# Attention block: lower K copy moved from ScalarE to a DMA, output-projection steps spread over both heads of a pair, and the second shift moved by one step

A Trainium2 kernel in raw Bass, reviewed for correctness before it was run.

## The reference

~~~python
import numpy as np
import jax
import jax.numpy as jnp
def _softmax(x, axis=-1):
    return jax.nn.softmax(x, axis=axis)
def _gelu(x):
    return jax.nn.gelu(x, approximate=True)
def _silu(x):
    return jax.nn.silu(x)
def _sigmoid(x):
    return jax.nn.sigmoid(x)
def _layernorm(x, axis=-1, eps=1e-5):
    m = jnp.mean(x, axis=axis, keepdims=True)
    v = jnp.var(x, axis=axis, keepdims=True)
    return (x - m) / jnp.sqrt(v + eps)
def _scatter_add(tgt, idx, src, axis=0):
    return tgt.at[idx].add(src)
def _segment_sum(src, seg, n):
    return jax.ops.segment_sum(src, seg, n)
kernel_name = 'mk_conv_seq_d2_conv_nchw512_606141'
def setup_inputs(seed: int = 0):
    np.random.seed(seed)
    _w = jnp.asarray
    def _rec_inputs():
        import jax
        import jax.numpy as jnp
        _gk = jax.random.key(seed)
        x = 7.22e-05 + 1 * jax.random.normal(jax.random.fold_in(_gk, 1), (16, 512, 32, 32), jnp.float32)
        return x
    x = _rec_inputs()
    def _L0_conv_setup():
        import jax, jax.numpy as jnp
        import numpy as np
        N_HEADS = 8
        D_K = 64
        SCALE = D_K ** (-0.5)
        key = jax.random.key(seed)
        k1, k2, k3, k4, k5 = jax.random.split(key, 5)
        C = 512
        inner = N_HEADS * D_K
        return {'x': jax.random.normal(k1, (16, C, 32, 32), dtype=jnp.float32), 'W_qkv': jax.random.normal(k2, (C, 3 * inner), dtype=jnp.float32) * C ** (-0.5), 'b_qkv': jax.random.normal(k3, (3 * inner,), dtype=jnp.float32) * 0.02, 'W_out': jax.random.normal(k4, (inner, C), dtype=jnp.float32) * inner ** (-0.5), 'b_out': jax.random.normal(k5, (C,), dtype=jnp.float32) * 0.02}
    _L0_conv_all = _L0_conv_setup()
    _L0_conv_in = {k: v for k, v in _L0_conv_all.items() if k in ('W_qkv', 'b_qkv', 'W_out', 'b_out', )}
    del _L0_conv_all
    def _L1_conv_setup():
        import jax, jax.numpy as jnp
        import numpy as np
        BN_EPS = 1e-05
        def relu6(v):
            return jnp.clip(v, 0.0, 6.0)
        key = jax.random.key(seed)
        ks = jax.random.split(key, 7)
        C, R = (512, 128)
        B, H, W = (8, 128, 128)
        x = jax.random.normal(ks[0], (B, C, H, W), dtype=jnp.float32)
        w_guide = jax.random.normal(ks[1], (R, C), dtype=jnp.float32) * (1.0 / np.sqrt(C))
        w_fuse = jax.random.normal(ks[2], (C, R), dtype=jnp.float32) * (1.0 / np.sqrt(R))
        bn_gamma = jax.random.normal(ks[3], (C,), dtype=jnp.float32) * 0.1 + 1.0
        bn_beta = jax.random.normal(ks[4], (C,), dtype=jnp.float32) * 0.1
        bn_mean = jax.random.normal(ks[5], (C,), dtype=jnp.float32) * 0.1
        bn_var = jax.random.uniform(ks[6], (C,), dtype=jnp.float32, minval=0.5, maxval=1.5)
        return {'x': x, 'w_guide': w_guide, 'w_fuse': w_fuse, 'bn_gamma': bn_gamma, 'bn_beta': bn_beta, 'bn_mean': bn_mean, 'bn_var': bn_var}
    _L1_conv_all = _L1_conv_setup()
    _L1_conv_in = {k: v for k, v in _L1_conv_all.items() if k in ('w_guide', 'w_fuse', 'bn_gamma', 'bn_beta', 'bn_mean', 'bn_var', )}
    del _L1_conv_all
    return {
        "x": x,
        "L0_conv_W_qkv": _L0_conv_in["W_qkv"],
        "L0_conv_b_qkv": _L0_conv_in["b_qkv"],
        "L0_conv_W_out": _L0_conv_in["W_out"],
        "L0_conv_b_out": _L0_conv_in["b_out"],
        "L1_conv_w_guide": _L1_conv_in["w_guide"],
        "L1_conv_w_fuse": _L1_conv_in["w_fuse"],
        "L1_conv_bn_gamma": _L1_conv_in["bn_gamma"],
        "L1_conv_bn_beta": _L1_conv_in["bn_beta"],
        "L1_conv_bn_mean": _L1_conv_in["bn_mean"],
        "L1_conv_bn_var": _L1_conv_in["bn_var"],
    }
def reference(x, L0_conv_W_qkv, L0_conv_b_qkv, L0_conv_W_out, L0_conv_b_out, L1_conv_w_guide, L1_conv_w_fuse, L1_conv_bn_gamma, L1_conv_bn_beta, L1_conv_bn_mean, L1_conv_bn_var):
    import jax
    import jax.numpy as jnp
    def _L0_conv_ref(x, W_qkv, b_qkv, W_out, b_out):
        import jax, jax.numpy as jnp
        import numpy as np
        N_HEADS = 8
        D_K = 64
        SCALE = D_K ** (-0.5)
        B, C, H, W = x.shape
        N = H * W
        xt = x.reshape(B, C, N).transpose(0, 2, 1)
        qkv = (xt @ W_qkv + b_qkv).reshape(B, N, N_HEADS, 3 * D_K)
        q, k, v = jnp.split(qkv, 3, axis=-1)
        attn = jnp.einsum('bihd,bjhd->bhij', q, k) * SCALE
        attn = jax.nn.softmax(attn, axis=-1)
        res = jnp.einsum('bhij,bjhd->bihd', attn, v).reshape(B, N, N_HEADS * D_K)
        res = res @ W_out + b_out + xt
        return res.transpose(0, 2, 1).reshape(B, C, H, W)
    def _L1_conv_ref(x, w_guide, w_fuse, bn_gamma, bn_beta, bn_mean, bn_var):
        import jax, jax.numpy as jnp
        import numpy as np
        BN_EPS = 1e-05
        def relu6(v):
            return jnp.clip(v, 0.0, 6.0)
        y = jnp.mean(x, axis=(2, 3))
        y = relu6(jnp.einsum('rc,bc->br', w_guide, y))
        y = jnp.einsum('cr,br->bc', w_fuse, y)
        inv_std = jax.lax.rsqrt(bn_var + BN_EPS)
        y = relu6((y - bn_mean) * inv_std * bn_gamma + bn_beta)
        return x + y[:, :, None, None]
    def _gn(v, G=32, eps=1e-5):
        B_, C_, H_, W_ = v.shape
        g = v.reshape(B_, G, C_ // G, H_, W_)
        m = jnp.mean(g, axis=(2, 3, 4), keepdims=True)
        s = jnp.var(g, axis=(2, 3, 4), keepdims=True)
        return ((g - m) / jnp.sqrt(s + eps)).reshape(v.shape)
    def _ln_c(v, eps=1e-6):
        m = jnp.mean(v, axis=1, keepdims=True)
        s = jnp.var(v, axis=1, keepdims=True)
        return (v - m) / jnp.sqrt(s + eps)
    def _ln_t(v, eps=1e-5):
        m = jnp.mean(v, axis=-1, keepdims=True)
        s = jnp.var(v, axis=-1, keepdims=True)
        return (v - m) / jnp.sqrt(s + eps)
    def _to_tokens(v):
        B_, C_, H_, W_ = v.shape
        return v.reshape(B_, C_, H_ * W_).transpose(0, 2, 1)
    def _from_tokens(t, like):
        B_, C_, H_, W_ = like.shape
        return t.transpose(0, 2, 1).reshape(B_, C_, H_, W_)
    x = _L0_conv_ref(x, L0_conv_W_qkv, L0_conv_b_qkv, L0_conv_W_out, L0_conv_b_out)
    x = _L1_conv_ref(x, L1_conv_w_guide, L1_conv_w_fuse, L1_conv_bn_gamma, L1_conv_bn_beta, L1_conv_bn_mean, L1_conv_bn_var)
    return x
_drawn_inputs = setup_inputs
def setup_inputs(seed=0):
    import zlib
    import numpy as np
    out = dict(_drawn_inputs(seed))
    spreads = {}
    factors = {'L1_conv_bn_gamma': 7.99, 'L1_conv_bn_var': 4.537}
    for name, (base, spread) in spreads.items():
        noise = np.random.default_rng([zlib.crc32(name.encode()), seed]).standard_normal(out[name].shape)
        drawn = base * np.exp(spread * noise) if base else spread * noise
        out[name] = jnp.asarray(drawn.astype(out[name].dtype))
    for name, factor in factors.items():
        out[name] = (out[name] * factor).astype(out[name].dtype)
    return out
~~~

## The kernel before

This version passed the check below.

Parts that the change does not touch are left out, as marked.

~~~python
from contextlib import ExitStack
import concourse.bass as bass
from concourse import mybir
P = 128
F32 = mybir.dt.float32
F32R = mybir.dt.float32r
ALU = mybir.AluOpType
ACT = mybir.ActivationFunctionType
AX_X = mybir.AxisListType.X
BATCH, C, TOK = 16, 512, 1024
HEADS, DK, RED = 8, 64, 128
CK = C // P
HALF = TOK // 2
KT = TOK // P
PAIRS = HEADS // 2
UNITS = 2 * KT
STEPS = HEADS * UNITS
QKV = 3 * DK
VW = DK + 1
LAG = 3
SCORE_BANKS, HI_BUFS, LO_BUFS, RAW_BUFS = 3, 4, 3, 3
SCALE = DK ** -0.5
BN_EPS = 1e-5
QK_AT = {0: 0, 3: 1}
MAX_ORDER = [(4 * half + qt, kh) for half in range(2) for kh in range(2) for qt in range(4)]
MAX_FROM = 3
MAX_LATE = MAX_FROM + len(MAX_ORDER) - UNITS
SHIFT1_AT, SHIFT0_AT = 4, 12
OUT_AT = {6: (0, 0), 7: (0, 1), 8: (0, 2), 9: (0, 3), 12: (1, 0), 13: (1, 1), 14: (1, 2), 15: (1, 3)}
POOL_LO = (4, 7, 10, 13)
DEN_AT, RCP_AT, NORM_AT, RES_AT = (11, 3), (13, 5), (0, 8), (1, 9)
X_AT = {6: (5, 8, 11, 14), 7: (1, 4, 7, 10)}
SEAM = [("qk", 0), ("v", 0), ("qk", 1), ("v", 1), ("out", 0, 0), ("v", 2), ("max", 0), ("out", 0, 1), ("max", 1),
        ("v", 3), ("max", 2), ("out", 0, 2), ("max", 3), ("out", 0, 3), ("v", 4), ("max", 4), ("max", 5),
        ("out", 1, 0), ("v", 5), ("max", 6), ("out", 1, 1), ("max", 7), ("out", 1, 2), ("v", 6), ("out", 1, 3),
        ("max", 8), ("max", 9), ("gate1",), ("max", 10), ("max", 11), ("gate2",), ("shift",), ("v", 7), ("max", 12)]
def seam(ends, begins):
    return [i for i in SEAM if (ends if i[0] in ("out", "gate1", "gate2") else begins)]
def beside(h, u):
    items = []
    if u in QK_AT and h + 1 < HEADS:
        items.append(("qk", h + 1, QK_AT[u]))
    if u == SHIFT1_AT:
        items.append(("shift", h, 1))
    if u in OUT_AT and h % 2 == 0 and h > 0:
        items.append(("out", h // 2 - 1, *OUT_AT[u]))
    if u < MAX_LATE:
        items.append(("max", h, u + UNITS - MAX_FROM))
    if u >= MAX_FROM and h + 1 < HEADS:
        items.append(("max", h + 1, u - MAX_FROM))
    if u == SHIFT0_AT and h + 1 < HEADS:
        items.append(("shift", h + 1, 0))
    return items
def lo_done(g):
    pool = g % UNITS in POOL_LO
    return pool, sum((i % UNITS in POOL_LO) == pool for i in range(g + 1))
LO_POOL = HEADS * len(POOL_LO)
LO_DVE = STEPS - LO_POOL
def attention_block_kernel(nc, x, w_qkv, b_qkv, w_out, b_out, w_guide, w_fuse, gamma, beta, mean, var, out):
    x_v = x.rearrange("b (k p) h w -> b p k (h w)", p=P)
    out_v = out.rearrange("b (k p) h w -> b p k (h w)", p=P)
    wq_v = w_qkv.rearrange("(k p) n -> p k n", p=P)
    with ExitStack() as ctx:
        def sb(name, shape, dt=F32):
            return ctx.enter_context(nc.sbuf_tensor(name, shape, dt))
        def sem(name):
            return ctx.enter_context(nc.semaphore(name))
        wqkv_hi = sb("wqkv_hi", [P, CK, 3 * C], F32R)
        wqkv_lo = sb("wqkv_lo", [P, CK, 3 * C], F32R)
        wout_hi = sb("wout_hi", [P, PAIRS, C], F32R)
        wout_lo = sb("wout_lo", [P, PAIRS, C], F32R)
        x_hi = sb("x_hi", [P, CK, TOK], F32R)
        x_lo = sb("x_lo", [P, CK, TOK], F32R)
        x_raw = sb("x_raw", [P, HALF])
        v_hi = sb("v_hi", [P, KT, HEADS * VW], F32R)
        v_lo = sb("v_lo", [P, KT, HEADS * VW], F32R)
        q_both = sb("q_both", [P, 2, TOK], F32R)
        k_twice = sb("k_twice", [P, 2, TOK], F32R)
        k_low = sb("k_low", [P, 2, TOK], F32R)
        q_shift = sb("q_shift", [P, 2, HALF], F32R)
# ... lines 81 to 95 left out
        fuse_t = sb("fuse_t", [P, C])
        b_qk = sb("b_qk", [P, HEADS])
        b_v = sb("b_v", [P, PAIRS])
        b_res = sb("b_res", [P, CK])
# ... lines 100 to 107 left out
        rcp_dram = nc.dram_tensor("rcp_dram", [2, HALF], F32, kind="Internal").ap()
        ps_s = ctx.enter_context(nc.psum_tensor("ps_s", [P, SCORE_BANKS, HALF], F32))
        ps_o = ctx.enter_context(nc.psum_tensor("ps_o", [P, 2, HALF], F32))
        ps_m = ctx.enter_context(nc.psum_tensor("ps_m", [P, 2, HALF], F32))
        ps_p = ctx.enter_context(nc.psum_tensor("ps_p", [P, HALF], F32))
# ... lines 113 to 133 left out
        pv_ps = sem("pv_ps")
        out_ps = sem("out_ps")
        gate1_ps = sem("gate1_ps")
        gate2_ps = sem("gate2_ps")
        qk_hi_done = sem("qk_hi_done")
        v_hi_done = sem("v_hi_done")
        top_row_done = sem("top_row_done")
        p_hi_done = sem("p_hi_done")
        p_raw_done = sem("p_raw_done")
        den_done = sem("den_done")
        res_hi_done = sem("res_hi_done")
        y_done = sem("y_done")
        qk_lo_done = sem("qk_lo_done")
        v_lo_done = sem("v_lo_done")
        max_done = sem("max_done")
        top_done = sem("top_done")
        p_lo_dve = sem("p_lo_dve")
        rcp_done = sem("rcp_done")
        norm_done = sem("norm_done")
        out_done = sem("out_done")
        avg_done = sem("avg_done")
        y1_done = sem("y1_done")
        y2_done = sem("y2_done")
        gate_chain = sem("gate_chain")
        p_lo_pool = sem("p_lo_pool")
        res_lo_done = sem("res_lo_done")
        shift_in = [sem("shift_in0"), sem("shift_in1")]
        den_spread = sem("den_spread")
        rcp_out = sem("rcp_out")
        rcp_in = sem("rcp_in")
        stored = sem("stored")
        half_cols = [slice(0, HALF), slice(HALF, TOK)]
        def rows(h):
            return slice(DK * (h % 2), DK * (h % 2) + DK)
        def last(n, m=1):
            return lambda b, i: b * (n * m) + (i + 1) * m
        n_qk = n_shift = n_head_half = last(2 * HEADS)
        n_pair_half = last(2 * PAIRS)
        n_v = last(KT)
        n_max = last(HEADS * 2 * KT)
        n_top = last(2 * HEADS)
        n_step = last(STEPS)
        n_out = last(PAIRS * 2 * CK)
        n_one = last(1)
        n_x = last(2 * CK)
        n_x_dma = last(2 * CK, 16)
        n_shift_dma = last(HEADS, 32)
        n_head_half_dma = last(2 * HEADS, 16)
        out_i = lambda p, half, m: (p * 2 + half) * CK + m
        block = ctx.enter_context(nc.Block())
        @block.sync
        def _(sp):
            flat = acc[:].rearrange("p k n -> p (k n)")
            def load_first_x(j):
                if j:
                    sp.wait_ge(x_lo_done, j)
                sp.dma_start(x_raw[:, :], x_v[0][:, j // 2, half_cols[j % 2]]).then_inc(x_loaded, 16)
            for part in range(2):
                if part:
                    sp.wait_ge(w_lo_done, 1)
                sp.dma_start(flat[:, 0:2 * 3 * C].rearrange("p (k n) -> p k n", k=2),
                             wq_v[:, 2 * part:2 * part + 2, :]).then_inc(w_loaded, 16)
                load_first_x(part)
                if part == 0:
                    sp.dma_start(bn[:, 0, :], gamma.rearrange("(k p) -> p k", p=P),
                                 allow_slow_non_contiguous=True).then_inc(vec_loaded, 16)
                    sp.dma_start(bn[:, 1, :], beta.rearrange("(k p) -> p k", p=P),
                                 allow_slow_non_contiguous=True).then_inc(vec_loaded, 16)
                    sp.dma_start(bn[:, 2, :], mean.rearrange("(k p) -> p k", p=P),
                                 allow_slow_non_contiguous=True).then_inc(vec_loaded, 16)
                    sp.dma_start(bn[:, 3, :], var.rearrange("(k p) -> p k", p=P),
                                 allow_slow_non_contiguous=True).then_inc(vec_loaded, 16)
                    sp.dma_start(tmp[:, 3, :], b_out.rearrange("(k p) -> p k", p=P),
                                 allow_slow_non_contiguous=True).then_inc(vec_loaded, 16)
                    sp.dma_start(b_qk[:, :], b_qkv.rearrange("(h j) -> j h", j=QKV)[0:P, :],
                                 allow_slow_non_contiguous=True).then_inc(vec_loaded, 16)
                    by_pair = b_qkv.rearrange("(q t j) -> t j q", t=2, j=QKV)
                    for t in range(2):
                        sp.dma_start(b_v[rows(t), :], by_pair[t, P:QKV, :],
                                 allow_slow_non_contiguous=True).then_inc(vec_loaded, 16)
            sp.wait_ge(w_lo_done, 2)
            sp.dma_start(flat[:, 0:PAIRS * C].rearrange("p (q n) -> p q n", q=PAIRS),
                         w_out.rearrange("(q p) n -> p q n", p=P)).then_inc(w_loaded, 16)
            sp.dma_start(flat[:, 2048:2560], w_guide).then_inc(w_loaded, 16)
            sp.dma_start(flat[:, 2560:3072].rearrange("p (k r) -> p k r", k=CK),
                         w_fuse.rearrange("(k p) r -> p k r", p=P)).then_inc(w_loaded, 16)
            def load_x(b, j):
                sp.wait_ge(x_lo_done, n_x(b, j - 1) if j else n_x(b - 1, 2 * CK - 1))
                sp.dma_start(x_raw[:, :], x_v[b][:, j // 2, half_cols[j % 2]]).then_inc(x_loaded, 16)
            def shift_operand(b, h, half):
                sp.wait_ge(top_row_done, n_shift(b, 2 * h + half))
                sp.dma_start(q_shift[0:DK, half, :].bitcast(F32),
                             q_both[0:DK, h % 2, half_cols[half]].bitcast(F32)).then_inc(shift_in[half], 16)
                sp.dma_start(q_shift[DK:DK + 1, half, :].bitcast(F32),
                             top_row[:, half, :].bitcast(F32)).then_inc(shift_in[half], 16)
            def spread_den(b, h, half):
                i = 2 * h + half
                sp.wait_ge(den_done, n_head_half(b, i))
                row = 0 if h % 2 == 0 else 31
                sp.dma_start(den_sp[:, :], den_rows[row:row + 1, :]).then_inc(den_spread, 16)
            def spread_rcp(b, h, half):
                i = 2 * h + half
                sp.wait_ge(rcp_done, n_head_half(b, i))
                sp.dma_start(rcp_dram[half].rearrange("(p a) -> p a", p=P), rcp_sp[:, :]).then_inc(rcp_out, 16)
                sp.wait_ge(rcp_out, n_head_half_dma(b, i))
                sp.dma_start(res[rows(h), half, :], rcp_dram[half].partition_broadcast(DK)).then_inc(rcp_in, 16)
            def attention(b, has_next):
                chunk = 0
                for h in range(HEADS):
                    for u in range(UNITS):
                        for item in beside(h, u):
                            if item[0] == "shift":
                                shift_operand(b, item[1], item[2])
                        if u == DEN_AT[0]:
                            spread_den(b, h, 0)
                        if u == DEN_AT[1] and h:
                            spread_den(b, h - 1, 1)
                        if u == RCP_AT[0]:
                            spread_rcp(b, h, 0)
                        if u == RCP_AT[1] and h:
                            spread_rcp(b, h - 1, 1)
                        if has_next and (h + (u + 2) // UNITS) in X_AT and (u + 2) % UNITS in X_AT[h + (u + 2) // UNITS]:
                            load_x(b + 1, chunk)
                            chunk += 1
            def end(b, has_next, items):
                spread_den(b, HEADS - 1, 1)
                spread_rcp(b, HEADS - 1, 1)
                for item in items:
                    if item[0] == "shift":
                        shift_operand(b + 1, 0, 0)
                for m in range(CK):
                    sp.wait_ge(y_done, b * CK + m + 1)
                    sp.dma_start(out_v[b][:, m, :], acc[:, m, :]).then_inc(stored, 16)
                sp.wait_ge(stored, b * (CK * 16) + CK * 16)
                if has_next:
                    sp.dma_start(acc[:, :, :], x_v[b + 1]).then_inc(acc_loaded, 16)
            for j in range(2, 2 * CK):
                load_first_x(j)
            sp.wait_ge(w_lo_done, 3)
            sp.wait_ge(tr_ps, 2)
            sp.wait_ge(b_ps, 1)
            sp.dma_start(acc[:, :, :], x_v[0]).then_inc(acc_loaded, 16)
            shift_operand(0, 0, 0)
            with sp.Fori(0, BATCH - 1) as b:
                attention(b, True)
                end(b, True, seam(True, True))
            attention(BATCH - 1, False)
            end(BATCH - 1, False, seam(True, False))
        @block.gpsimd
        def _(pool):
            nc.gpsimd.memset(ident[:, :], 0.0).then_inc(consts_done, 1)
            nc.gpsimd.memset(v_hi[:, :, :].bitcast(F32), 1.0).then_inc(consts_done, 1)
            nc.gpsimd.memset(v_lo[:, :, :].bitcast(F32), 0.0).then_inc(consts_done, 1)
            pool.wait_ge(consts_done, 3)
            nc.gpsimd.memset(k_low[DK:P, :, :].bitcast(F32), 1.0).then_inc(consts_done, 1)
            pool.wait_ge(consts_done, 4)
            nc.gpsimd.affine_select(out=ident[:, :], in_=ident[:, :], compare_op=ALU.not_equal, fill=1.0,
                                    base=0, pattern=[[-1, P]], channel_multiplier=1).then_inc(consts_done, 1)
            def split_x(b, j):
                pool.wait_ge(x_hi_done, n_x(b, j))
                cols = (slice(None), j // 2, half_cols[j % 2])
                nc.gpsimd.tensor_tensor(out=x_lo[cols], in0=x_raw[:, :], in1=x_hi[cols].bitcast(F32),
                                        op=ALU.subtract).then_inc(x_lo_done, 1)
            def split_res(b, p, half):
                pool.wait_ge(res_hi_done, n_pair_half(b, 2 * p + half))
                nc.gpsimd.tensor_tensor(out=res_lo[:, half_cols[half]], in0=res[:, half, :],
                                        in1=res_hi[:, half_cols[half]].bitcast(F32),
                                        op=ALU.subtract).then_inc(res_lo_done, 1)
            def attention(b, has_next):
                chunk = 0
                for g in range(STEPS):
                    h, u = divmod(g, UNITS)
                    if lo_done(g)[0]:
# ... lines 307 to 309 left out
                        nc.gpsimd.tensor_tensor(out=p_lo[:, g % LO_BUFS, :], in0=p_raw[:, g % RAW_BUFS, :],
                                                in1=p_hi[:, g % HI_BUFS, :].bitcast(F32),
                                                op=ALU.subtract).then_inc(p_lo_pool, 1)
                    if h and h % 2 == 0 and u in RES_AT:
                        split_res(b, h // 2 - 1, RES_AT.index(u))
                    if has_next and h in X_AT and u in X_AT[h]:
                        split_x(b + 1, chunk)
                        chunk += 1
            def end(b):
                split_res(b, PAIRS - 1, 0)
                split_res(b, PAIRS - 1, 1)
            for j in range(2 * CK):
                split_x(0, j)
            with pool.Fori(0, BATCH - 1) as b:
                attention(b, True)
                end(b)
            attention(BATCH - 1, False)
            end(BATCH - 1)
        @block.scalar
        def _(act):
            flat = acc[:].rearrange("p k n -> p (k n)")
            act.wait_ge(std_in, 1)
            nc.scalar.activation(tmp[:, 1, :], tmp[:, 0, :], ACT.Sqrt).then_inc(std_done, 1)
            def split_x(b, j):
                act.wait_ge(x_loaded, n_x_dma(b, j))
                nc.scalar.activation(x_hi[:, j // 2, half_cols[j % 2]], x_raw[:, :],
                                     ACT.Copy).then_inc(x_hi_done, 1)
            def qk(b, h, half):
                act.wait_ge(qk_ps, n_qk(b, 2 * h + half))
                cols = (h % 2, half_cols[half])
                nc.scalar.activation(q_both[(slice(0, DK), *cols)], ps_p[0:DK, :], ACT.Identity,
                                     bias=b_qk[0:DK, h:h + 1])
                nc.scalar.activation(k_twice[(slice(DK, P), *cols)], ps_p[DK:P, :], ACT.Identity,
                                     bias=b_qk[DK:P, h:h + 1])
                nc.scalar.activation(k_twice[(slice(0, DK), *cols)], ps_p[DK:P, :], ACT.Identity,
                                     bias=b_qk[DK:P, h:h + 1]).then_inc(qk_hi_done, 1)
            def v(b, kt):
                act.wait_ge(v_ps, n_v(b, kt))
                nc.scalar.activation(v_hi[:, kt, :].rearrange("p (h j) -> p h j", j=VW)[:, :, 0:DK],
                                     ps_s[:, kt % SCORE_BANKS, :].rearrange("p (h j) -> p h j", j=DK),
                                     ACT.Copy).then_inc(v_hi_done, 1)
            def shift(b, h, half):
                act.wait_ge(shift_ps, n_shift(b, 2 * h + half))
                if h:
                    act.wait_ge(shift_in[half], n_shift_dma(b, h - 1))
                nc.scalar.activation(top_row[:, half, :], ps_p[0:4, 0:P], ACT.Copy,
                                     scale=-1.0).then_inc(top_row_done, 1)
            def den(b, h, half):
                i = 2 * h + half
                act.wait_ge(pv_ps, n_step(b, h * UNITS + half * KT + KT - 1))
                if i:
                    act.wait_ge(den_spread, n_head_half_dma(b, i - 1))
                at = DK if h % 2 == 0 else DK - 32
                nc.scalar.activation(den_rows[:, :], ps_o[at:at + 32, half, :], ACT.Copy).then_inc(den_done, 1)
            def split_res(b, p, half):
                act.wait_ge(norm_done, n_head_half(b, 2 * (2 * p + 1) + half))
                if p:
                    act.wait_ge(out_ps, n_out(b, out_i(p - 1, half, CK - 1)))
                nc.scalar.activation(res_hi[:, half_cols[half]], res[:, half, :],
                                     ACT.Copy).then_inc(res_hi_done, 1)
            def attention(b, has_next):
                chunk = 0
                for g in range(STEPS):
# ... lines 373 to 386 left out
                    for item in beside(h, u):
                        if item[0] == "qk":
                            qk(b, item[1], item[2])
                        if item[0] == "shift":
                            shift(b, item[1], item[2])
                    if u == DEN_AT[0]:
                        den(b, h, 0)
                    if u == DEN_AT[1] and h:
                        den(b, h - 1, 1)
                    if u in RES_AT and h and h % 2 == 0:
                        split_res(b, h // 2 - 1, RES_AT.index(u))
                    if has_next and h in X_AT and u in X_AT[h]:
                        if chunk == 0:
                            act.wait_ge(qk_ps, n_qk(b, 2 * HEADS - 1))
                        split_x(b + 1, chunk)
                        chunk += 1
            def between(b, nb, items):
                for item in items:
                    if item[0] == "qk":
                        qk(nb, 0, item[1])
                    if item[0] == "v":
                        v(nb, item[1])
# ... lines 409 to 414 left out
            def gate(b):
                act.wait_ge(y2_done, n_one(b, 0))
                for m in range(CK):
                    nc.scalar.activation(acc[:, m, :], acc[:, m, :], ACT.Identity,
                                         bias=y2[:, 3, m:m + 1]).then_inc(y_done, 1)
            for part in range(2):
                act.wait_ge(w_loaded, 16 * (part + 1))
# ... lines 422 to 432 left out
            with act.Fori(0, BATCH - 1) as b:
                attention(b, True)
                den(b, HEADS - 1, 1)
                between(b, b + 1, seam(True, True))
                gate(b)
            attention(BATCH - 1, False)
            den(BATCH - 1, HEADS - 1, 1)
            between(BATCH - 1, BATCH, seam(True, False))
            gate(BATCH - 1)
        @block.vector
        def _(dve):
# ... lines 444 to 473 left out
            dve.wait_ge(b_ps, 1)
            nc.vector.tensor_tensor(out=b_res[:, :], in0=ps_p[:, 0:CK], in1=tmp[:, 3, :],
                                    op=ALU.add).then_inc(b_done, 1)
            def qk(b, h, half):
                dve.wait_ge(qk_hi_done, n_qk(b, 2 * h + half))
                cols = (h % 2, half_cols[half])
                nc.vector.scalar_tensor_tensor(out=q_both[(slice(DK, P), *cols)], in0=ps_p[0:DK, :],
                                               scalar=b_qk[0:DK, h:h + 1],
                                               in1=q_both[(slice(0, DK), *cols)].bitcast(F32),
                                               op0=ALU.add, op1=ALU.subtract)
                nc.vector.scalar_tensor_tensor(out=k_low[(slice(0, DK), *cols)], in0=ps_p[DK:P, :],
                                               scalar=b_qk[DK:P, h:h + 1],
                                               in1=k_twice[(slice(DK, P), *cols)].bitcast(F32),
                                               op0=ALU.add, op1=ALU.subtract).then_inc(qk_lo_done, 1)
            def v(b, kt):
                dve.wait_ge(v_hi_done, n_v(b, kt))
                cols = [t[:, kt, :].rearrange("p (h j) -> p h j", j=VW)[:, :, 0:DK] for t in (v_lo, v_hi)]
                nc.vector.tensor_tensor(out=cols[0],
                                        in0=ps_s[:, kt % SCORE_BANKS, :].rearrange("p (h j) -> p h j", j=DK),
                                        in1=cols[1].bitcast(F32), op=ALU.subtract).then_inc(v_lo_done, 1)
            def row_max(b, h, i):
                qt, kh = MAX_ORDER[i]
# ... lines 496 to 504 left out
            def out_add(b, p, half, m):
# ... lines 506 to 509 left out
                else:
                    dve.wait_ge(out_done, n_out(b, i - 2 * CK))
                to = acc[:, m, half_cols[half]]
                if p < PAIRS - 1:
                    nc.vector.tensor_tensor(out=to, in0=ps_p[:, :], in1=to, op=ALU.add).then_inc(out_done, 1)
                else:
                    nc.vector.scalar_tensor_tensor(out=to, in0=ps_p[:, :], scalar=1.0, in1=to, op0=ALU.mult,
                                                   op1=ALU.add, accum_out=sums[:, m, half:half + 1]).then_inc(out_done, 1)
            def reciprocal(b, h, half):
# ... lines 519 to 533 left out
            def attention(b):
                for g in range(STEPS):
                    h, u = divmod(g, UNITS)
                    if g:
                        p_low(b, g - 1)
                    if u - 1 in QK_AT and h + 1 < HEADS:
                        qk(b, h + 1, QK_AT[u - 1])
                    for item in beside(h, u):
                        if item[0] == "max":
# ... lines 543 to 545 left out
                    if u == RCP_AT[0]:
                        reciprocal(b, h, 0)
                    if u == RCP_AT[1] and h:
                        reciprocal(b, h - 1, 1)
                    if u in NORM_AT and h:
                        normalise(b, h - 1, NORM_AT.index(u))
                p_low(b, STEPS - 1)
            gate_links = 5
            def between(b, nb, items):
                links = [0]
                def chain(ins):
                    links[0] += 1
                    ins.then_inc(gate_chain, 1)
                    dve.wait_ge(gate_chain, b * gate_links + links[0])
                if ("out", 0, 0) in items:
                    normalise(b, HEADS - 1, 0)
                for item in items:
                    if item[0] == "qk":
                        qk(nb, 0, item[1])
                    if item[0] == "v":
                        v(nb, item[1])
                    if item[0] == "max":
                        row_max(nb, 0, item[1])
                    if item == ("out", 0, 0):
                        reciprocal(b, HEADS - 1, 1)
                    if item == ("out", 0, 3):
                        normalise(b, HEADS - 1, 1)
                    if item[0] == "out":
                        out_add(b, PAIRS - 1, item[1], item[2])
# ... lines 575 to 579 left out
                    if item[0] == "gate1":
                        dve.wait_ge(gate1_ps, n_one(b, 0))
                        nc.vector.tensor_scalar(y1[:, :], ps_p[:, 0:1], 0.0, 6.0, ALU.max, ALU.min).then_inc(y1_done, 1)
                    if item[0] == "gate2":
                        dve.wait_ge(gate2_ps, n_one(b, 0))
                        chain(nc.vector.tensor_tensor(out=y2[:, 1, :], in0=ps_p[:, 0:CK], in1=bn_scale[:, :], op=ALU.mult))
                        chain(nc.vector.tensor_tensor(out=y2[:, 2, :], in0=y2[:, 1, :], in1=bn_shift[:, :], op=ALU.add))
                        chain(nc.vector.tensor_scalar(y2[:, 1, :], y2[:, 2, :], 0.0, 6.0, ALU.max, ALU.min))
# ... lines 588 to 597 left out
        def _(pe):
            flat = acc[:].rearrange("p k n -> p (k n)")
            mm = nc.tensor.matmul
            pe.wait_ge(consts_done, 5)
            pe.wait_ge(w_loaded, 16 * 5)
            pe.wait_ge(vec_loaded, 16 * 8)
            for k in range(CK):
                done = nc.tensor.transpose(ps_m[:, 0, k * P:(k + 1) * P], flat[:, 2048 + k * P:2048 + (k + 1) * P], ident[:, :])
# ... lines 606 to 609 left out
            for m in range(CK):
                for q in range(PAIRS):
                    done = mm(ps_p[:, m:m + 1], flat[:, q * C + m * P:q * C + (m + 1) * P], b_v[:, q:q + 1],
                              start=(q == 0), stop=(q == PAIRS - 1))
            done.then_inc(b_ps, 1)
            def split3(to, pairs):
                n = 3 * len(pairs)
                i = 0
                for a_hi, a_lo, b_hi, b_lo in pairs:
                    for a, c in ((a_hi, b_hi), (a_hi, b_lo), (a_lo, b_hi)):
                        done = mm(to, a, c, start=(i == 0), stop=(i == n - 1))
                        i += 1
                return done
            def qk(b, h, half, free):
                free()
                if h == 0:
                    pe.wait_ge(x_lo_done, n_x(b, 2 * CK - 1))
                w, t = slice(h * QKV, h * QKV + P), half_cols[half]
                split3(ps_p[:, :], [(wqkv_hi[:, k, w], wqkv_lo[:, k, w], x_hi[:, k, t], x_lo[:, k, t])
                                    for k in range(CK)]).then_inc(qk_ps, 1)
            def v(b, kt):
                if kt >= SCORE_BANKS:
                    pe.wait_ge(v_lo_done, n_v(b, kt - SCORE_BANKS))
                t = slice(kt * P, (kt + 1) * P)
                w_v = [w[:, :, :].rearrange("p k (h j) -> p k h j", j=QKV)[:, :, :, P:QKV] for w in (wqkv_hi, wqkv_lo)]
                split3(ps_s[:, kt % SCORE_BANKS, :], [(x_hi[:, k, t], x_lo[:, k, t], w_v[0][:, k], w_v[1][:, k])
                                                      for k in range(CK)]).then_inc(v_ps, 1)
            def row_max(b, h, i):
                qt, kh = MAX_ORDER[i]
                if i in (0, 4):
                    pe.wait_ge(qk_lo_done, n_qk(b, 2 * h + i // 4))
                if h or i >= 2:
                    pe.wait_ge(max_done, n_max(b, h * 2 * KT + i - 2))
                mm(ps_m[:, i % 2, :], q_both[:, h % 2, qt * P:(qt + 1) * P],
                   k_twice[:, h % 2, half_cols[kh]], start=True, stop=True).then_inc(max_ps, 1)
            def shift(b, h, half, free):
                free()
                pe.wait_ge(top_done, n_top(b, 2 * h + half))
                nc.tensor.transpose(ps_p[0:4, 0:P], top[:, h % 2, 4 * half:4 * half + 4],
                                    ident[:, :]).then_inc(shift_ps, 1)
            def out_proj(b, p, half, m, free):
                free()
                pe.wait_ge(res_lo_done, n_pair_half(b, 2 * p + half))
                w, t = slice(m * P, (m + 1) * P), half_cols[half]
                split3(ps_p[:, :], [(wout_hi[:, p, w], wout_lo[:, p, w], res_hi[:, t], res_lo[:, t])]).then_inc(out_ps, 1)
            def scores(b, g):
                h, u = divmod(g, UNITS)
                half, kt = divmod(u, KT)
                if g >= SCORE_BANKS:
                    pe.wait_ge(p_raw_done, n_step(b, g - SCORE_BANKS))
                else:
                    pe.wait_ge(v_lo_done, n_v(b, KT - 1))
                if kt == 0:
                    pe.wait_ge(shift_in[half], n_shift_dma(b, h))
                keys = slice(kt * P, (kt + 1) * P)
                to = ps_s[:, g % SCORE_BANKS, :]
                mm(to, k_twice[:, h % 2, keys], q_both[:, h % 2, half_cols[half]], start=True, stop=False)
                mm(to, k_low[0:DK + 1, h % 2, keys], q_shift[0:DK + 1, half, :],
                   start=False, stop=True).then_inc(score_ps, 1)
            def values(b, g):
                h, u = divmod(g, UNITS)
                half, kt = divmod(u, KT)
                if kt == 0 and h:
                    pe.wait_ge(norm_done, n_head_half(b, 2 * (h - 1) + half))
                at = h * VW if h % 2 == 0 else h * VW - DK
                cols = slice(at, at + P)
                to = ps_o[:, half, :]
                pe.wait_ge(p_hi_done, n_step(b, g))
                mm(to, v_hi[:, kt, cols], p_hi[:, g % HI_BUFS, :], start=(kt == 0), stop=False)
                mm(to, v_lo[:, kt, cols], p_hi[:, g % HI_BUFS, :], start=False, stop=False)
                by_pool, n = lo_done(g)
                if by_pool:
                    pe.wait_ge(p_lo_pool, b * LO_POOL + n)
                else:
                    pe.wait_ge(p_lo_dve, b * LO_DVE + n)
                mm(to, v_hi[:, kt, cols], p_lo[:, g % LO_BUFS, :], start=False, stop=(kt == KT - 1)).then_inc(pv_ps, 1)
            reader = [None]
            def free():
                if reader[0]:
                    pe.wait_ge(*reader[0])
            def shared(item, b):
                kind = item[0]
                if kind == "qk":
                    qk(b, item[1], item[2], free)
                    reader[0] = (qk_lo_done, n_qk(b, 2 * item[1] + item[2]))
                if kind == "shift":
                    shift(b, item[1], item[2], free)
# ... lines 697 to 700 left out
            def attention(b):
                reader[0] = (top_row_done, n_shift(b, 0))
                for g in range(STEPS + LAG):
# ... lines 704 to 707 left out
                    if g < STEPS:
                        for item in beside(*divmod(g, UNITS)):
                            if item[0] == "max":
                                row_max(b, item[1], item[2])
                            else:
                                shared(item, b)
            def between(b, nb, items):
                for item in items:
                    if item[0] == "qk":
                        shared(("qk", 0, item[1]), nb)
                    if item[0] == "v":
                        v(nb, item[1])
# ... lines 720 to 725 left out
                    if item[0] == "gate1":
                        free()
                        pe.wait_ge(avg_done, n_one(b, 0))
                        for k in range(CK):
                            done = mm(ps_p[:, 0:1], guide_t[:, k, :], avg[:, k:k + 1], start=(k == 0), stop=(k == CK - 1))
                        done.then_inc(gate1_ps, 1)
                        reader[0] = (y1_done, n_one(b, 0))
                    if item[0] == "gate2":
                        free()
                        for m in range(CK):
                            done = mm(ps_p[:, m:m + 1], fuse_t[:, m * P:(m + 1) * P], y1[:, :], start=True, stop=True)
                        done.then_inc(gate2_ps, 1)
                        reader[0] = (y2_done, n_one(b, 0))
            pe.wait_ge(w_lo_done, 3)
            pe.wait_ge(tr_done, 2)
            reader[0] = (b_done, 1)
            between(0, 0, seam(False, True))
            with pe.Fori(0, BATCH - 1) as b:
                attention(b)
                between(b, b + 1, seam(True, True))
            attention(BATCH - 1)
            between(BATCH - 1, BATCH, seam(True, False))
_INS = ["x", "L0_conv_W_qkv", "L0_conv_b_qkv", "L0_conv_W_out", "L0_conv_b_out", "L1_conv_w_guide", "L1_conv_w_fuse",
        "L1_conv_bn_gamma", "L1_conv_bn_beta", "L1_conv_bn_mean", "L1_conv_bn_var"]
_OUTS = [((16, 512, 32, 32), "float32")]
def kernel(**inputs):
# ... lines 752 to 757 left out
    for name in _INS:
        a = _np.ascontiguousarray(inputs[name])
        arrays[f"in_{name}_dram"] = a
        args.append(nc.dram_tensor(f"in_{name}_dram", a.shape, _mybir.dt.from_np(a.dtype), kind="ExternalInput").ap())
    for i, (shape, dtype) in enumerate(_OUTS):
        dt = _mybir.dt.from_np(_np.dtype(dtype))
        args.append(nc.dram_tensor(f"out_{i}_dram", shape, dt, kind="ExternalOutput").ap())
# ... lines 765 to 768 left out
~~~

## The change

The change takes work off ScalarE by dropping the third activation of `qk` and letting the sync queue copy the rounded K rows from partitions 64–127 to 0–63, with one semaphore per token half (`k_in`) that TensorE waits on before the first row-max matmuls. It also spreads the eight output-projection groups of a head pair over two heads, four per head at steps 7, 9, 11 and 14, so that the shared PSUM bank `ps_p` is less crowded. The second-half shift moves from step 4 to step 5, and the sync queue's seam is reordered so that the K copies of the next batch go out before the last reciprocal's broadcast.

~~~diff
--- before.py
+++ after.py
@@ -24,10 +24,10 @@
 QK_AT = {0: 0, 3: 1}
 MAX_ORDER = [(4 * half + qt, kh) for half in range(2) for kh in range(2) for qt in range(4)]
 MAX_FROM = 3
 MAX_LATE = MAX_FROM + len(MAX_ORDER) - UNITS
-SHIFT1_AT, SHIFT0_AT = 4, 12
-OUT_AT = {6: (0, 0), 7: (0, 1), 8: (0, 2), 9: (0, 3), 12: (1, 0), 13: (1, 1), 14: (1, 2), 15: (1, 3)}
+SHIFT1_AT, SHIFT0_AT = 5, 12
+OUT_AT = {7: 0, 9: 1, 11: 2, 14: 3}
 POOL_LO = (4, 7, 10, 13)
 DEN_AT, RCP_AT, NORM_AT, RES_AT = (11, 3), (13, 5), (0, 8), (1, 9)
 X_AT = {6: (5, 8, 11, 14), 7: (1, 4, 7, 10)}
 SEAM = [("qk", 0), ("v", 0), ("qk", 1), ("v", 1), ("out", 0, 0), ("v", 2), ("max", 0), ("out", 0, 1), ("max", 1),
@@ -41,10 +41,10 @@
     if u in QK_AT and h + 1 < HEADS:
         items.append(("qk", h + 1, QK_AT[u]))
     if u == SHIFT1_AT:
         items.append(("shift", h, 1))
-    if u in OUT_AT and h % 2 == 0 and h > 0:
-        items.append(("out", h // 2 - 1, *OUT_AT[u]))
+    if u in OUT_AT and h > 1:
+        items.append(("out", h // 2 - 1, h % 2, OUT_AT[u]))
     if u < MAX_LATE:
         items.append(("max", h, u + UNITS - MAX_FROM))
     if u >= MAX_FROM and h + 1 < HEADS:
         items.append(("max", h + 1, u - MAX_FROM))
@@ -156,8 +156,9 @@
         y2_done = sem("y2_done")
         gate_chain = sem("gate_chain")
         p_lo_pool = sem("p_lo_pool")
         res_lo_done = sem("res_lo_done")
+        k_in = [sem("k_in0"), sem("k_in1")]
         shift_in = [sem("shift_in0"), sem("shift_in1")]
         den_spread = sem("den_spread")
         rcp_out = sem("rcp_out")
         rcp_in = sem("rcp_in")
@@ -177,8 +178,9 @@
         n_one = last(1)
         n_x = last(2 * CK)
         n_x_dma = last(2 * CK, 16)
         n_shift_dma = last(HEADS, 32)
+        n_head_dma = last(HEADS, 16)
         n_head_half_dma = last(2 * HEADS, 16)
         out_i = lambda p, half, m: (p * 2 + half) * CK + m
         block = ctx.enter_context(nc.Block())
         @block.sync
@@ -219,8 +221,13 @@
                          w_fuse.rearrange("(k p) r -> p k r", p=P)).then_inc(w_loaded, 16)
             def load_x(b, j):
                 sp.wait_ge(x_lo_done, n_x(b, j - 1) if j else n_x(b - 1, 2 * CK - 1))
                 sp.dma_start(x_raw[:, :], x_v[b][:, j // 2, half_cols[j % 2]]).then_inc(x_loaded, 16)
+            def twice(b, h, half):
+                sp.wait_ge(qk_hi_done, n_qk(b, 2 * h + half))
+                cols = (h % 2, half_cols[half])
+                sp.dma_start(k_twice[(slice(0, DK), *cols)].bitcast(F32),
+                             k_twice[(slice(DK, P), *cols)].bitcast(F32)).then_inc(k_in[half], 16)
             def shift_operand(b, h, half):
                 sp.wait_ge(top_row_done, n_shift(b, 2 * h + half))
                 sp.dma_start(q_shift[0:DK, half, :].bitcast(F32),
                              q_both[0:DK, h % 2, half_cols[half]].bitcast(F32)).then_inc(shift_in[half], 16)
@@ -243,8 +250,10 @@
                     for u in range(UNITS):
                         for item in beside(h, u):
                             if item[0] == "shift":
                                 shift_operand(b, item[1], item[2])
+                            if item[0] == "qk":
+                                twice(b, item[1], item[2])
                         if u == DEN_AT[0]:
                             spread_den(b, h, 0)
                         if u == DEN_AT[1] and h:
                             spread_den(b, h - 1, 1)
@@ -256,10 +265,13 @@
                             load_x(b + 1, chunk)
                             chunk += 1
             def end(b, has_next, items):
                 spread_den(b, HEADS - 1, 1)
-                spread_rcp(b, HEADS - 1, 1)
                 for item in items:
+                    if item[0] == "qk":
+                        twice(b + 1, 0, item[1])
+                    if item == ("out", 0, 0):
+                        spread_rcp(b, HEADS - 1, 1)
                     if item[0] == "shift":
                         shift_operand(b + 1, 0, 0)
                 for m in range(CK):
                     sp.wait_ge(y_done, b * CK + m + 1)
@@ -272,8 +284,10 @@
             sp.wait_ge(w_lo_done, 3)
             sp.wait_ge(tr_ps, 2)
             sp.wait_ge(b_ps, 1)
             sp.dma_start(acc[:, :, :], x_v[0]).then_inc(acc_loaded, 16)
+            for half in range(2):
+                twice(0, 0, half)
             shift_operand(0, 0, 0)
             with sp.Fori(0, BATCH - 1) as b:
                 attention(b, True)
                 end(b, True, seam(True, True))
@@ -339,10 +353,8 @@
                 cols = (h % 2, half_cols[half])
                 nc.scalar.activation(q_both[(slice(0, DK), *cols)], ps_p[0:DK, :], ACT.Identity,
                                      bias=b_qk[0:DK, h:h + 1])
                 nc.scalar.activation(k_twice[(slice(DK, P), *cols)], ps_p[DK:P, :], ACT.Identity,
-                                     bias=b_qk[DK:P, h:h + 1])
-                nc.scalar.activation(k_twice[(slice(0, DK), *cols)], ps_p[DK:P, :], ACT.Identity,
                                      bias=b_qk[DK:P, h:h + 1]).then_inc(qk_hi_done, 1)
             def v(b, kt):
                 act.wait_ge(v_ps, n_v(b, kt))
                 nc.scalar.activation(v_hi[:, kt, :].rearrange("p (h j) -> p h j", j=VW)[:, :, 0:DK],
@@ -637,8 +649,9 @@
             def row_max(b, h, i):
                 qt, kh = MAX_ORDER[i]
                 if i in (0, 4):
                     pe.wait_ge(qk_lo_done, n_qk(b, 2 * h + i // 4))
+                    pe.wait_ge(k_in[i // 4], n_head_dma(b, h))
                 if h or i >= 2:
                     pe.wait_ge(max_done, n_max(b, h * 2 * KT + i - 2))
                 mm(ps_m[:, i % 2, :], q_both[:, h % 2, qt * P:(qt + 1) * P],
                    k_twice[:, h % 2, half_cols[kh]], start=True, stop=True).then_inc(max_ps, 1)
~~~

## The check

The check is the build for the chip, then a run in the instruction-level simulator with its race detector on. The run must end, and the outputs must be finite and agree with the reference within bounds. The ways it can end:

A. it passes
B. a data race: two accesses to the same memory (SBUF, PSUM or DRAM) that nothing orders, a PSUM bank conflict among them
C. a semaphore race: a wait that different increments can meet, or an increment or clear that is not ordered with a wait and can change what the wait sees
D. deadlock or hang: instructions wait on each other for ever, whether the build finds the cycle, the simulator stops, or the run times out
E. NaN or inf turns up in an output or on the way
F. wrong values: finite, but they differ from the reference by more than the check allows
G. a read of memory that was never written or still holds another tile's data, or an access out of bounds
H. the build refuses the kernel: no space, an operand or instruction that the hardware rules do not allow, or a check of the builder such as low-precision accumulation
I. the chip stops the program with an error

## The review, before the run

Notation: (h, u) is head and step.

**`k_twice` lower half, new DMA.**
- RAW in: `twice` waits on `qk_hi_done`, which is now attached to the activation that writes the DMA's source.
- RAW out: `row_max` waits on `k_in[i // 4]` at i = 0 and i = 4. `MAX_ORDER` first uses key half 1 at i = 4, so this is early enough. The head's scores come later in TensorE order.
- WAR on the destination: head h+2 reuses the slot. Its `twice` follows TensorE's `qk(h+2)` at (h+1, 0) and (h+1, 3), which is after every score of head h.
- WAR on the source: ScalarE overwrites rows 64–127 after `qk_ps(h+2)`. That follows `row_max(h, 0)` and `row_max(h, 4)`, which waited for the DMA.
- The F32 bitcast of an F32R tensor for a DMA is already used for `q_shift`.

**`k_in` counts.** `n_head_dma(b, h)` is b·128 + (h+1)·16, with one DMA of 16 per head and half.
- Head 0 of batch 0 is issued before the loop, and head 0 of batch b+1 in `end`. Heads 1–7 are issued at (h−1, 0) and (h−1, 3). The last `end` has no "qk" items.
- Each next DMA on a semaphore follows TensorE's wait for the previous one, so two are never in flight together.

**Sync-queue order.**
- At (h, 0), `twice` needs only ScalarE and TensorE at (h, 0).
- At (h, 3) it precedes `spread_den`, and ScalarE likewise does `qk` before `den`.
- In the seam, both copies precede `spread_rcp(7, 1)`. TensorE's `qk(nb, 0, 1)` needs DVE's first `qk`, which comes after `normalise(7, 0)`. That broadcast was issued at (7, 13).
- After the seam the queue waits on `stored`. This delays `twice(1, 0)` but forms no cycle, because `gate` does not depend on it.

**Output projection.**
- The new tuple still has four fields. Heads 2–7 give (p, half) = (0,0), (0,1), (1,0), (1,1), (2,0), (2,1), so `out_i` still rises by one and the `out_ps`/`out_done` counts hold.
- `res_hi` for (p+1, 1) is rewritten at (2p+4, 9) after `out_ps(p, 1, 3)`, which is issued at (2p+3, 14).
- `ps_p` is guarded by `free()`. Out at 11, shift at 12 and out at 14 each wait for the previous reader.
- The seam's first `qk` now waits on `out_done(2,1,3)`, which DVE produces at (7, 14).

**Least trusted place: `res[:, 1, :]`.**
- `split_res(p, 1)` on GpSimd reads it at (2p+2, 9). The DMA in `spread_rcp(2p+2, 1)` overwrites half its rows at (2p+3, 5), and besides its own `rcp_out` the sync queue waits there only on `rcp_done`.
- Formerly DVE's `out_add(p, 1, ·)` at steps 12–15 closed this. Those adds now come at (2p+3, 7), after the overwrite.
- Another chain remains. GpSimd's `p_lo` at u = 10 and 13 follows its `split_res`. TensorE's `values` waits on `p_lo_pool`, then raises `pv_ps`. ScalarE's `den(2p+2, 1)` waits for the last `pv_ps`, followed by `den_done`, `den_spread`, the reciprocal and `rcp_done`.
- The chain needs a later GpSimd completion to imply the earlier one. Per the Trainium skill (GPSIMD Engine Reference), an instruction completes only when all eight cores are done, and each core finishes its share of one instruction before starting the next.
- ScalarE's own read is before its `den` in program order.
- Half 0 keeps the old protection: `out_add(p, 0, 0)` at step 7 precedes the reciprocal at step 13.

**Shift at step 5.** `top` is complete after `max` 15 at (h, 2). `shift_in[1]` is needed only at step 8. `q_shift` half 1 was last read at (h−1, 15).

**Numerics.** The copy is byte-exact and the accumulation order into `acc` is unchanged.

**Not visible.** The bodies of `reciprocal` and `normalise` are left out. A wait there on `out_ps` of half 1 would deadlock, but they have no reason to wait on it.

Chances: A 0.85, B 0.07, C 0.02, D 0.03, E 0.00, F 0.01, G 0.01, H 0.01, I 0.00.

Forecast: A

## The result

The version passed the check.

## An earlier try

An earlier version of this change failed with a semaphore race:

~~~text
SemaphoreRace: SP (I-89) increments semaphore 147:k_in from 16 to 32 and is not ordered after PE (I-5549)'s wait for it >= 16, which can be met by SP (I-87) (incremented it to 16) and also by this update: on hardware the wait may pass after either.
~~~

From that version to this one:

~~~diff
--- before.py
+++ after.py
@@ -151,19 +151,19 @@
         rcp_done = sem("rcp_done")
         norm_done = sem("norm_done")
         out_done = sem("out_done")
         avg_done = sem("avg_done")
         y1_done = sem("y1_done")
         y2_done = sem("y2_done")
         gate_chain = sem("gate_chain")
         p_lo_pool = sem("p_lo_pool")
         res_lo_done = sem("res_lo_done")
-        k_in = sem("k_in")
+        k_in = [sem("k_in0"), sem("k_in1")]
         shift_in = [sem("shift_in0"), sem("shift_in1")]
         den_spread = sem("den_spread")
         rcp_out = sem("rcp_out")
         rcp_in = sem("rcp_in")
         stored = sem("stored")
         half_cols = [slice(0, HALF), slice(HALF, TOK)]
         def rows(h):
             return slice(DK * (h % 2), DK * (h % 2) + DK)
         def last(n, m=1):
@@ -173,18 +173,19 @@
         n_v = last(KT)
         n_max = last(HEADS * 2 * KT)
         n_top = last(2 * HEADS)
         n_step = last(STEPS)
         n_out = last(PAIRS * 2 * CK)
         n_one = last(1)
         n_x = last(2 * CK)
         n_x_dma = last(2 * CK, 16)
         n_shift_dma = last(HEADS, 32)
+        n_head_dma = last(HEADS, 16)
         n_head_half_dma = last(2 * HEADS, 16)
         out_i = lambda p, half, m: (p * 2 + half) * CK + m
         block = ctx.enter_context(nc.Block())
         @block.sync
         def _(sp):
             flat = acc[:].rearrange("p k n -> p (k n)")
             def load_first_x(j):
                 if j:
                     sp.wait_ge(x_lo_done, j)
@@ -219,19 +220,19 @@
             sp.dma_start(flat[:, 2560:3072].rearrange("p (k r) -> p k r", k=CK),
                          w_fuse.rearrange("(k p) r -> p k r", p=P)).then_inc(w_loaded, 16)
             def load_x(b, j):
                 sp.wait_ge(x_lo_done, n_x(b, j - 1) if j else n_x(b - 1, 2 * CK - 1))
                 sp.dma_start(x_raw[:, :], x_v[b][:, j // 2, half_cols[j % 2]]).then_inc(x_loaded, 16)
             def twice(b, h, half):
                 sp.wait_ge(qk_hi_done, n_qk(b, 2 * h + half))
                 cols = (h % 2, half_cols[half])
                 sp.dma_start(k_twice[(slice(0, DK), *cols)].bitcast(F32),
-                             k_twice[(slice(DK, P), *cols)].bitcast(F32)).then_inc(k_in, 16)
+                             k_twice[(slice(DK, P), *cols)].bitcast(F32)).then_inc(k_in[half], 16)
             def shift_operand(b, h, half):
                 sp.wait_ge(top_row_done, n_shift(b, 2 * h + half))
                 sp.dma_start(q_shift[0:DK, half, :].bitcast(F32),
                              q_both[0:DK, h % 2, half_cols[half]].bitcast(F32)).then_inc(shift_in[half], 16)
                 sp.dma_start(q_shift[DK:DK + 1, half, :].bitcast(F32),
                              top_row[:, half, :].bitcast(F32)).then_inc(shift_in[half], 16)
             def spread_den(b, h, half):
                 i = 2 * h + half
                 sp.wait_ge(den_done, n_head_half(b, i))
@@ -643,19 +644,19 @@
                     pe.wait_ge(v_lo_done, n_v(b, kt - SCORE_BANKS))
                 t = slice(kt * P, (kt + 1) * P)
                 w_v = [w[:, :, :].rearrange("p k (h j) -> p k h j", j=QKV)[:, :, :, P:QKV] for w in (wqkv_hi, wqkv_lo)]
                 split3(ps_s[:, kt % SCORE_BANKS, :], [(x_hi[:, k, t], x_lo[:, k, t], w_v[0][:, k], w_v[1][:, k])
                                                       for k in range(CK)]).then_inc(v_ps, 1)
             def row_max(b, h, i):
                 qt, kh = MAX_ORDER[i]
                 if i in (0, 4):
                     pe.wait_ge(qk_lo_done, n_qk(b, 2 * h + i // 4))
-                    pe.wait_ge(k_in, n_head_half_dma(b, 2 * h + i // 4))
+                    pe.wait_ge(k_in[i // 4], n_head_dma(b, h))
                 if h or i >= 2:
                     pe.wait_ge(max_done, n_max(b, h * 2 * KT + i - 2))
                 mm(ps_m[:, i % 2, :], q_both[:, h % 2, qt * P:(qt + 1) * P],
                    k_twice[:, h % 2, half_cols[kh]], start=True, stop=True).then_inc(max_ps, 1)
             def shift(b, h, half, free):
                 free()
                 pe.wait_ge(top_done, n_top(b, 2 * h + half))
                 nc.tensor.transpose(ps_p[0:4, 0:P], top[:, h % 2, 4 * half:4 * half + 4],
                                     ident[:, :]).then_inc(shift_ps, 1)
~~~

## Which parts matter

Each of these was run through the same check:

- the change without its part at lines 343 to 641 (from `bias=b_qk[DK:P, h:h + 1])`) of the kernel before: failed with a data race ("RaceCondition: Single-core race (core 0) / READ(k_twice) without proper synchronization with prior op WRITE(k_twice) that updates k_in0 to 16, but this READ only waited on k_in0 >= 0. The prior op is SDMA packets on HWDGE queue of SP (qSPDynamicHW) engines 0,1,2,3,4,5,6,7,8,9,10,11,12,13,14,15 (#22 on engine 0). / Prior Instruction I-87 :  SP DMACopy wait:S[qk_hi_done]>=1 out=[dt.float32@k_twice_set:[[2048, 64], [1, 512]]] in=[dt.float32@k_twice_set+131072:[[2048, 64], [1, 512]]] queue=qSPDynamicHW mode=Copy oob_is_err=True cce_op=AluOpType.bypass single")

## Why

**Count on `k_in`.** TensorE's wait now reads `pe.wait_ge(k_in[i // 4], n_head_dma(b, h))`, that is b·128 + (h+1)·16.
- Each of the two semaphores gets one DMA of 16 per head. Head 0 comes from the startup loop or from `end`. Heads 1–7 come from `attention` at (h−1, 0) and (h−1, 3).
- What matters is that the next DMA on a semaphore cannot start before TensorE has passed the wait for the previous one.
- Half 0 of head h is waited for in `row_max(h, 0)`, at (h−1, 3). The next DMA on `k_in[0]` waits on `qk_hi_done`, which follows TensorE's `qk(h+1, 0)` at (h, 0).
- Half 1 is waited for at (h−1, 7), and the next `qk` for it is at (h, 3). For head 0 both waits sit in the seam, before (0, 0). After head 7 the next `qk` of each half is in the seam, later than its waits at (6, 3) and (6, 7).

**The small slip: one semaphore for both halves.** The earlier try had it and failed.
- In `SEAM`, ("qk", 1) comes before ("max", 0). In the loop, `qk(h, 1)` at (h−1, 3) is listed before `row_max(h, 0)` at the same step.
- The half-1 copy could therefore be issued while TensorE still waited for half 0. The tool reported the increment "from 16 to 32" as able to meet the wait for 16.
- A copy's 16 is a sum over several DMA engines. The Trainium skill ("DMA: Bandwidth & Descriptors") states that two DMAs in flight on one semaphore can fill a wait together before the first has landed, and asks for one semaphore per in-flight slot. Splitting by half does this.

**The wait itself.** The run without the part at lines 343 to 641 kept ScalarE's third activation and dropped TensorE's wait. It failed with a race between the DMA's write of `k_twice` and a read that "only waited on k_in0 >= 0". The report does not name the reader. In the printed code DVE and the copies themselves read only rows 64–127, so a read of the copied rows is TensorE's. The run shows that `qk_lo_done` does not cover the DMA. It does not test the two halves of that part one by one.

**Reuse of `k_twice`.** `twice` for head h+2 waits on `sp.wait_ge(qk_hi_done, ...)`, which follows TensorE's `qk` for that head, issued after all scores of head h. The source rows are overwritten only after `qk_ps` of head h+2. TensorE had by then waited for head h's copy.

**`res[:, 1, :]`.** GpSimd reads it at (2p+2, 9), and the sync queue overwrites half its rows at (2p+3, 5). The old order through `out_add` is gone, because those adds moved to (2p+3, 7) and later. A chain that remains is this:
- GpSimd's `p_lo` at u = 10 and 13, later in its program
- `p_lo_pool`, then `pv_ps`
- `den(2p+2, 1)`, then `den_done` and `den_spread`
- `rcp_done`, on which `spread_rcp` waits

Had `POOL_LO` held no step after 9, this path would be missing (not run). The pass fits the chain but does not prove that the detector relied on it.

**Output projection.** Heads 2–7 give (p, half) in the order (0,0), (0,1), …, (2,1), so `out_i` still rises by one. For p = 0 and 1, `res_hi` half 1 is rewritten at (2p+4, 9), after the wait on `out_ps` for the group issued at (2p+3, 14). `free()` still guards `ps_p` between sharers.

**Sync queue in the seam.** Both copies now precede `spread_rcp`. DVE reaches that reciprocal at ("out", 0, 0), ahead of ("max", 0), where TensorE first waits on `k_in`. By the printed code neither order makes a cycle; the old one was not run.

The output spacing, the moved shift and the seam order had no run of their own. The bodies of `reciprocal` and `normalise` are not printed.

## On a chip

The ordering of `res[:, 1, :]` needs a later GpSimd completion to imply the earlier one. That is inferred from the GPSIMD page of the Trainium skill (all eight cores must finish, each taking instructions in order), and no chip run is shown. Nothing shown says whether the change makes the kernel faster.

## The review in hindsight

The forecast of A was right. The deciding step is "Each next DMA on a semaphore follows TensorE's wait for the previous one, so two are never in flight together." That is the property the earlier try lacked and the split by half supplies.

The review stated it without counting steps: `row_max(h, 0)` at (h−1, 3) against `qk(h+1, 0)` at (h, 0), and `row_max(h, 4)` at (h−1, 7) against `qk(h+1, 1)` at (h, 3). The conclusion stands, but the numbers are what separate this version from the shared semaphore.

The left-out run bears out the point "RAW out: `row_max` waits on `k_in[i // 4]`". Naming `res[:, 1, :]` as the least trusted place was sound. The change did remove the ordering through `out_add`, and the review found another chain before choosing A.

## What to carry to other kernels

When a copy moves from a compute engine to a DMA, its readers need a wait from which the DMA's completion follows, such as one on the DMA's own semaphore or on a later signal of an engine that waited for it; the old producer's semaphore no longer covers the bytes. Give each DMA that can be in flight at the same time and is waited for separately its own semaphore. Then check, along the waits between the engines and not by step numbers alone, that the next increment on each is ordered after the wait for the previous one, or after the completion of the previous DMA itself. Do this also at the seam and at startup, where two copies are issued back to back.
